# A change to a kernel

A Trainium2 kernel in raw Bass. Each change is traced through the code before it is run; then its result is given, and at the end why.

## The inputs

From the reference program:

~~~python
kernel_name = 'mk_macaron_d2_jaxref_r8_868f95'
~~~

The reference program's inputs, by name, type and shape:

~~~text
L0_attn_src: float32 [1, 2048, 128]
L0_attn_Wq: float32 [128, 1024]
L0_attn_bq: float32 [1024]
L0_attn_Wk: float32 [128, 1024]
L0_attn_bk: float32 [1024]
L0_attn_Wv: float32 [128, 1024]
L0_attn_bv: float32 [1024]
L0_attn_Wo: float32 [1024, 128]
L0_attn_bo: float32 [128]
L0_attn_W1: float32 [128, 512]
L0_attn_b1: float32 [512]
L0_attn_W2: float32 [512, 128]
L0_attn_b2: float32 [128]
L0_attn_g1: float32 [128]
L0_attn_be1: float32 [128]
L0_attn_g2: float32 [128]
L0_attn_be2: float32 [128]
L0_ffn_w_gate: float32 [352, 128]
L0_ffn_w_up: float32 [352, 128]
L0_ffn_w_down: float32 [128, 352]
L1_attn_Wk: float32 [128, 128]
L1_attn_bk: float32 [128]
L1_attn_Wv: float32 [128, 512]
L1_attn_bv: float32 [512]
L1_attn_Wf: float32 [512, 128]
L1_attn_bf: float32 [128]
L1_ffn_w1: float32 [128, 512]
L1_ffn_b1: float32 [512]
L1_ffn_w2: float32 [512, 128]
L1_ffn_b2: float32 [128]
~~~

## The kernel

This version passes the check below. Parts that the changes do not touch are left out, as marked.

~~~python
from contextlib import ExitStack
import concourse.bass as bass
from concourse import mybir
F32 = mybir.dt.float32
BF16 = mybir.dt.bfloat16
U32 = mybir.dt.uint32
ALU = mybir.AluOpType
ACT = mybir.ActivationFunctionType
AX_X = mybir.AxisListType.X
P = 128
S = 2048
D = 128
TILES = S // P
HD = 1024
PAIRS = HD // P
FF = 512
FJ = FF // P
GI = 352
GC = [(0, 128), (128, 128), (256, 96)]
BLK = 16
GRP = 256
GROUPS = S // GRP
H = 16
QD = D // H
VD = FF // H
# ... lines 26 to 31 stand in the diff
ROUND = 1.5 * 2.0 ** 22
EXPONENT = 0x7F800000
Q_PART = [0, 0, 1, 1, 0, 2]
K_PART = [0, 1, 0, 1, 2, 0]
COMBOS = len(Q_PART)
MASKED = -(2.0 ** 100)
MAX_ROW = COMBOS * QD
BIAS_K, BIAS_Q, BIAS_O, BIAS_2, BIAS_F2, BIAS_F, BIAS_V, BIAS_END = 0, 1024, 2048, 2176, 2304, 2432, 2560, 3072
def in_turn(*generators):
    left = list(generators)
    while left:
# ... lines 43 to 47 left out
class Steps:
    def __init__(self, engine, semaphore):
        self.engine, self.semaphore, self.n = engine, semaphore, 0
    def did(self, instruction):
        instruction.then_inc(self.semaphore, 1)
        self.n += 1
        return self.n
    def wait(self, n):
        self.engine.wait_ge(self.semaphore, n)
class Bank:
    def __init__(self, view):
        self.view, self.readers = view, []
    def read_by(self, *readers):
        self.readers = list(readers)
    def free(self, pe):
        for semaphore, value in self.readers:
            pe.wait_ge(semaphore, value)
        self.readers = []
def build(nc, A, out):
    ctx = ExitStack()
    with ctx:
        def sb(name, shape, dt=F32):
            return ctx.enter_context(nc.sbuf_tensor(name, shape, dt))
        def sem(name):
            return ctx.enter_context(nc.semaphore(name))
        psum = ctx.enter_context(nc.psum_tensor("psum", [P, 8 * 512], F32))
        def bank(b, n=1):
            return psum[:, 512 * b:512 * (b + n)]
        X = sb("X", [P, TILES, D])
        xe = sb("xe", [P, 2, D])
        ident = sb("ident", [P, P])
# ... lines 79 to 89 left out
        eWk = sb("eWk", [P, D])
        eWv = sb("eWv", [P, FF])
# ... lines 92 to 98 left out
        ebk = sb("ebk", [P, 1])
# ... lines 100 to 119 left out
        arena = sb("arena", [P, ARENA])
        def carver():
            at = [0]
# ... lines 123 to 177 left out
        wzsel = arena[:, AT2 + 2 * P:AT2 + 2 * P + PAIRS * P].rearrange("p (a b) -> p a b", a=PAIRS)
        ce = carver()
        KK = ce([PAIRS, S], BF16)
        QS = [ce([2, PAIRS, CH], BF16), ce([2, PAIRS, CH], BF16)]
        V = ce([TILES, H, VD + 1])
        RING = 6
        pr = ce([RING, CH])
        OT = [ce([CH]), ce([CH])]
        ON = ce([TPC, FF])
        GT = ce([FF])
# ... lines 188 to 200 stand in the diff
        s_wq, s_wt, s_we = sem("weights_quantised"), sem("weights_turned"), sem("weights_copied")
        s_rows = sem("bias_rows_split")
        s_tables = sem("tables_cast")
        s_var = [sem(f"variance_{u}") for u in range(6)]
        s_rstd = [sem(f"rstd_{u}") for u in range(6)]
        s_wrnd = sem("weights_rounded")
        s_xr, s_xq, s_xt, s_xqT = sem("x_rounded"), sem("x_quantised"), sem("x_turned"), sem("x_turned_copied")
        s_gu, s_tanh, s_hid = sem("gate_up"), sem("tanh"), sem("hidden")
        s_hr, s_hq, s_ht, s_hqT = sem("h_rounded"), sem("h_quantised"), sem("h_turned"), sem("h_turned_copied")
        s_down, s_xa = sem("down"), sem("x_after_fp4")
        s_n1, s_n1t, s_n1T = sem("n1"), sem("n1_turned"), sem("n1_turned_copied")
        s_k, s_ke, s_kb, s_g, s_kacc = sem("k"), sem("k_exp"), sem("k_ready"), sem("g"), sem("k_summed")
        s_m = sem("mix_pe")
        s_ma, s_mv = sem("mix_copied_by_act"), sem("mix_made_by_dve")
        s_q, s_qe, s_qt = sem("q"), sem("q_exp"), sem("q_ready")
        s_den, s_z, s_zb, s_qz = sem("den"), sem("z_parts"), sem("z_spread"), sem("q_scaled")
        s_o, s_o1, s_x1, s_x1t, s_x1T = sem("o"), sem("o_read"), sem("x1"), sem("x1_turned"), sem("x1_turned_copied")
        s_ff, s_gel, s_y, s_y1, s_xb = sem("ff"), sem("gelu"), sem("y"), sem("y_read"), sem("x_after_attn")
        s_xd, s_xdt, s_xdT = sem("xd"), sem("xd_turned"), sem("xd_turned_copied")
        s_rh, s_relu, s_yd, s_xf = sem("rh"), sem("relu"), sem("yd"), sem("x_after_relu")
        s_xe, s_xet, s_xeT = sem("xe"), sem("xe_turned"), sem("xe_turned_copied")
        s_xp = sem("x_plus_xe")
        s_kp, s_kpc, s_v, s_vc = sem("kp"), sem("kp_copied"), sem("v"), sem("v_copied")
        s_pt, s_ptd, s_kk = sem("parts"), sem("parts_stored"), [sem(f"kk_loaded_{c}") for c in range(CHUNKS)]
# ... lines 225 to 231 stand in the diff
        s_out = sem("stored")
        banks = [Bank(bank(b)) for b in range(8)]
        def blocks(x, nb):
            return x.rearrange("p (a b) -> p a b", b=BLK) if nb * BLK == x.shape[1] else x
        def spread(s, nb):
            return s.unsqueeze(2).to_broadcast([P, nb, BLK])
        def units(T):
            w = (T + 1) * P
# ... lines 240 to 247 stand in the diff
            return [step for _, _, step in sorted(keyed, key=lambda y: y[:2])]
        def steps_at(i, count, *steps):
            return [(name, i - lag) for name, lag in steps if 0 <= i - lag < count]
        def first_pass():
            out = []
            for i in range(TILES + 7):
                out += steps_at(i, TILES, ("add_stats_n", 4), ("x_stats", 0), ("k_ready", 6), ("n_norm", 4),
                                ("x_turn", 1), ("h_turn", 3), ("g", 7), ("n_turn", 5))
                out += [("quotients", i, i - 2, TILES)]
                out += steps_at(i, TILES, ("gate_up", 1), ("down", 3), ("k", 5))
            return out
        def second_pass():
            out = []
            for i in range(GROUPS + 7):
                a = steps_at(i, GROUPS, ("q0", 0), ("z0", 1), ("z1", 1), ("q1", 0), ("x1_turn", 2), ("z2", 1),
                             ("z3", 1), ("ff0", 2), ("den", 0), ("out_add", 1), ("ff1", 2), ("out_norm", 1),
                             ("y_add", 2), ("y_norm", 2))
                b = []
                for k in (2 * i - 6, 2 * i - 5):
                    if k < 0:
                        continue
                    n = TILES + k
                    b += [(name, TILES + t) for name, t in steps_at(
                        k, TILES, ("d_add", 6), ("add_stats_d", 4), ("x_stats", 0), ("d_norm", 4), ("x_turn", 1),
                        ("d_turn", 5), ("h_turn", 3))]
                    b += [("quotients", n, n - 2, 2 * TILES)]
# ... lines 274 to 299 stand in the diff
                put(u + AV_LAG, "values", u)
                if kb == TPC * (c + 1) - 1:
                    pair = PAIRS * c + hp
                    put(u + AV_LAG, "copy_pair", pair)
                    put(u + AV_LAG + 2, "turn_pair", pair)
                    if hp == PAIRS - 1:
                        end = u + AV_LAG
                        put(end + 3, "gelu", c)
                        for j in range(TPC):
                            t = TPC * c + j
                            put(end + 4 + 2 * j, "turn_g", t)
                            put(end + 5 + 2 * j, "wf", t)
                            first = end + (13 + 12 * j if c + 1 < CHUNKS else 6 + 2 * j)
                            gap = 2 if c + 1 < CHUNKS else 1
                            for k, name in enumerate(("f_stats", "d_norm", "d_turn", "d_hidden", "d_out", "d_add")):
                                put(first + gap * k, name, 2 * TILES + t)
            out = []
            for u in sorted(at):
                maxes = [x for x in at[u] if x[0] == "max"]
                others = [x for x in at[u] if x[0] != "max"]
# ... lines 320 to 326 stand in the diff
                    ready.append(x)
# ... lines 328 to 338 stand in the diff
                    steps[kind](*args)
        def tile(n):
            return n % TILES
        def bank_gu(n):
            return 0 if n < TILES else 4
        def bank_xt(n):
# ... lines 345 to 350 stand in the diff
        block = ctx.enter_context(nc.Block())
        @block.sync
        def _(sp):
            sp.dma_start(ident[:, :], A["c_ident"]).then_inc(s_ld["x"], 16)
            for q in range(4):
                sp.dma_start(X[:, 4 * q:4 * q + 4, :],
                             A["L0_attn_src"][0, 512 * q:512 * q + 512, :].rearrange("(t p) d -> p t d", p=P)
                             ).then_inc(s_ld["x"], 16)
            for name, t, rows in (("eWk", eWk, A["L1_attn_Wk"]), ("eWv", eWv, A["L1_attn_Wv"]),
                                  ("fW1", fW1, A["L1_ffn_w1"])):
                sp.dma_start(t[:, :], rows).then_inc(s_ld["e"], 16)
            for t, rows in ((eWf, A["L1_attn_Wf"]), (fW2, A["L1_ffn_w2"])):
                sp.dma_start(t[:, :, :], rows.rearrange("(j p) n -> p j n", p=P)).then_inc(s_ld["e"], 16)
            sp.dma_start(fb1[:, :], A["L1_ffn_b1"]).then_inc(s_ld["e"], 16)
            sp.dma_start(ebk[:, :], A["L1_attn_bk"].rearrange("(p a) -> p a", a=1)).then_inc(s_ld["e"], 16)
            def store_parts(c):
                sp.wait_ge(s_pt, TPC * (c + 1))
                q = slice(CH * c, CH * c + CH)
                for part in range(3):
                    sp.dma_start(scr[part, :, :, q].rearrange("k p s -> p k s"), parts[:, part, :, :]
                                 ).then_inc(s_ptd, 16)
                sp.wait_ge(s_ptd, 48 * (c + 1))
                if c == 0:
                    sp.wait_ge(s_att, 4)
                for par in range(2):
                    for n in range(COMBOS):
                        rows = slice(64 * par + QD * n, 64 * par + QD * n + QD)
# ... lines 378 to 383 stand in the diff
                        rows = slice(64 * par + QD * n, 64 * par + QD * n + QD)
# ... lines 385 to 414 stand in the diff
            me = Steps(pool, s_pool)
            v = nc.gpsimd
            def rstd(u, n, t):
                pool.wait_ge(s_var[u], n)
                v.tensor_tensor(rs[:, u, t:t + 1], ve[:, u, t:t + 1], mhalf[:, :], ALU.pow).then_inc(s_rstd[u], 1)
            def to_fp4(x, m, scale, nb, rounded, n, quantised):
                pool.wait_ge(rounded, n)
                k = me.did(v.tensor_tensor(x, x, m, ALU.subtract))
                me.wait(k)
# ... lines 424 to 429 left out
            v.tensor_copy(identb[:, :], ident[:, :]).then_inc(s_tables, 1)
# ... lines 431 to 442 left out
            def sum_k(t):
# ... lines 444 to 446 left out
                v.tensor_tensor(KACC, KACC, Kb[t % 2], ALU.add).then_inc(s_kacc, 1)
            def gain(u, src, dst, g, last):
# ... lines 449 to 452 left out
                me.wait(k)
                if u == 2:
                    v.tensor_tensor(dst, src, bb, ALU.add).then_inc(last, 1)
                    return
                k = me.did(v.tensor_tensor(src, src, bb, ALU.add))
                me.wait(k)
                v.tensor_tensor(dst, dst, src, ALU.add).then_inc(last, 1)
# ... lines 460 to 469 left out
            def y_norm(g):
                gain(3, z2[g % 2], X[:, 2 * g:2 * g + 2, :], g, s_xb)
                if g == GROUPS - 1:
                    pool.wait_ge(s_y, GROUPS)
                    v.memset(V[:, :, :, VD], 1.0).then_inc(s_att, 1)
                    for qs in QS:
                        v.memset(qs.rearrange("p a b c -> p (a b c)").bitcast(U32), 0).then_inc(s_att, 1)
            def e_norm(t):
                pool.wait_ge(s_xe, t + 1)
                v.tensor_tensor(X[:, t, :], X[:, t, :], xe[:, t % 2, :], ALU.add).then_inc(s_xp, 1)
            follow(x_stats=x_stats, quotients=quotients, add_stats_n=lambda t: rstd(1, t + 1, t), g=sum_k,
                   out_add=out_add, out_norm=out_norm, y_add=y_add, y_norm=y_norm,
                   add_stats_d=lambda n: rstd(4, n - TILES + 1, tile(n)), e_stats=lambda t: rstd(5, t + 1, t),
                   e_norm=e_norm, f_stats=lambda n: rstd(4, n - TILES + 1, tile(n)))
        @block.scalar
        def _(act):
            v = nc.scalar
            for k, name in enumerate(("L0_ffn_w_gate", "L0_ffn_w_up")):
                if k == 0:
                    act.wait_ge(s_set, 1)
                act.dma_start(wr[:, 3 * D * k:3 * D * k + 2 * D].rearrange("p (j n) -> p j n", j=2),
                              A[name][0:256, :].rearrange("(j p) n -> p j n", p=P)).then_inc(s_ld["wr"], 16)
                act.dma_start(wr[0:96, 3 * D * k + 2 * D:3 * D * k + 3 * D], A[name][256:GI, :]
                              ).then_inc(s_ld["wr"], 16)
            act.dma_start(wr[:, 6 * D:6 * D + GI], A["L0_ffn_w_down"]).then_inc(s_ld["wr"], 16)
            for name, at, n in (("L0_attn_bk", BIAS_K, HD), ("L0_attn_bq", BIAS_Q, HD), ("L0_attn_bo", BIAS_O, D),
                                ("L0_attn_b2", BIAS_2, D), ("L1_ffn_b2", BIAS_F2, D), ("L1_attn_bf", BIAS_F, D),
                                ("L1_attn_bv", BIAS_V, FF)):
                act.dma_start(wrow[0:1, at:at + n], A[name].rearrange("(a n) -> a n", a=1)).then_inc(s_ld["row"], 16)
            for t, name in ((wmask[:, 0, :], "c_mask_qk"), (wmask[:, 1, :], "c_mask_kq"), (wzsel, "c_zsel")):
                act.dma_start(t, A[name]).then_inc(s_ld["table"], 16)
            act.dma_start(same_head[:, :], A["c_same_head"]).then_inc(s_ld["const"], 16)
            act.dma_start(head_of[:, :, :], A["c_head_of"]).then_inc(s_ld["const"], 16)
            for t, name in ((Wk, "Wk"), (Wq, "Wq"), (Wv, "Wv"), (W1, "W1")):
                act.dma_start(t, A["L0_attn_" + name]).then_inc(s_ld["b"], 16)
            for t, name in ((Wo, "Wo"), (W2, "W2")):
                act.dma_start(t, A["L0_attn_" + name].rearrange("(j p) n -> p j n", p=P)).then_inc(s_ld["b"], 16)
            act.dma_start(b1[:, :], A["L0_attn_b1"]).then_inc(s_ld["b"], 16)
            act.dma_start(bvb, A["L0_attn_bv"].partition_broadcast(P)).then_inc(s_ld["b"], 16)
            for n, name in enumerate(("g1", "be1", "g2", "be2")):
                act.dma_start(gains[:, n, :], A["L0_attn_" + name].partition_broadcast(P)).then_inc(s_ld["b"], 16)
            act.wait_ge(s_wt, 1)
            for k in range(2):
                v.copy(WguT[:, k, :], bank(k)[:, 0:GI]).then_inc(s_we, 1)
            v.copy(WdT[:, 0:2, :], bank(2)[:, 0:2 * P].rearrange("p (a b) -> p a b", a=2)).then_inc(s_we, 1)
            v.copy(WdT[0:96, 2, :], bank(2)[0:96, 2 * P:3 * P]).then_inc(s_we, 1)
            def x_copy(n):
# ... lines 517 to 519 left out
                v.copy(xqT[:, n % 2, :], bank(bank_xt(n))[:, 0:P]).then_inc(s_xqT, 1)
            def h_copy(n):
# ... lines 522 to 525 left out
                v.copy(hqT[:, n % 2, 0:2, :], b[:, 0:2 * P].rearrange("p (a b) -> p a b", a=2)).then_inc(s_hqT, 1)
                v.copy(hqT[0:96, n % 2, 2, :], b[0:96, 2 * P:3 * P]).then_inc(s_hqT, 1)
# ... lines 528 to 532 left out
            def n_copy(t):
                act.wait_ge(s_n1t, t + 1)
                v.copy(XNT[:, P * t:P * t + P], bank(6)[:, P:2 * P]).then_inc(s_n1T, 1)
            def k_exp(t):
# ... lines 537 to 539 left out
                v.activation(Eb[t % 2], bank(2, 2), ACT.Exp, bias=mone[:, 0:1]).then_inc(s_ke, 1)
            def mix():
                act.wait_ge(s_g, TILES)
                v.copy(Gs, bank(4, 2)).then_inc(s_ma, 1)
                act.wait_ge(s_m, 3)
                v.copy(KVT.rearrange("p a b -> p (a b)"), bank(2, 2)).then_inc(s_ma, 1)
                act.wait_ge(s_m, 4)
                v.copy(Mw.rearrange("p a b -> p (a b)"), bank(0, 2)).then_inc(s_ma, 1)
            def q_exp(g, hf):
# ... lines 549 to 551 left out
                v.activation(Eb[hf], bank(0, 2), ACT.Exp, bias=mone[:, 0:1]).then_inc(s_qe, 1)
            def x1_copy(g):
# ... lines 554 to 556 left out
                v.copy(x1T[g % 2], bank(3)[:, 0:GRP]).then_inc(s_x1T, 1)
            def gelu_ff(g, k):
# ... lines 559 to 561 left out
                for j in (2 * k, 2 * k + 1):
                    v.activation(HT[g % 2][:, j, :], bank(2)[:, GRP * (j % 2):GRP * (j % 2) + GRP],
                                 ACT.Gelu, bias=b1[:, j:j + 1]).then_inc(s_gel, 1)
            def d_copy(n):
# ... lines 566 to 569 left out
                v.copy(xdT[:, n % 2, :], bank(bank_d(n))[:, 0:P]).then_inc(s_xdT, 1)
            def d_relu(n):
# ... lines 572 to 576 left out
                    act.wait_ge(s_yd, m - 1)
                for j in range(FJ):
                    v.activation(rh[:, n % 2, j, :], bank(bank_d(n))[:, P * j:P * j + P], ACT.Relu,
                                 bias=fb1[:, j:j + 1]).then_inc(s_relu, 1)
            def e_turn(t):
                act.wait_ge(s_xet, t + 1)
                if t == 0:
# ... lines 584 to 597 stand in the diff
                act.wait_ge(s_st, n + 1)
# ... lines 599 to 604 stand in the diff
                v.activation(o, o, ACT.Gelu).then_inc(s_og, 1)
            def g_copy(n):
                act.wait_ge(s_gt, n + 1)
                if n:
                    act.wait_ge(s_wf, n)
                v.copy(GT, bank(7)).then_inc(s_gtc, 1)
# ... lines 611 to 617 stand in the diff
            me = Steps(dve, s_dve)
            v.memset(wr, 0.0).then_inc(s_set, 1)
            v.memset(mhalf[:, :], -0.5).then_inc(s_set, 1)
            v.memset(mone[:, :], -1.0).then_inc(s_set, 1)
            v.memset(onesb[:, :], 1.0).then_inc(s_set, 1)
            v.memset(ones1[:, :], 1.0).then_inc(s_set, 1)
            v.memset(bias_rows[:, :], 0.0).then_inc(s_set, 1)
            v.memset(KACC, 0.0).then_inc(s_set, 1)
            def quantise(x, y, m, s, nb, rounded):
# ... lines 627 to 630 left out
                me.wait(k)
                k = me.did(v.tensor_scalar(s[:, 0, :], s[:, 1, :], 1.0 / 6.0, 1e-12, ALU.mult, ALU.max))
                yield
                me.wait(k)
                k = me.did(v.reciprocal(s[:, 2, :], s[:, 0, :]))
                yield
                me.wait(k)
# ... lines 638 to 640 left out
                me.wait(k)
                k = me.did(v.tensor_scalar(m.bitcast(U32), y.bitcast(U32), EXPONENT, None, ALU.bitwise_and))
                yield
                me.wait(k)
                k = me.did(v.tensor_scalar(m, m, 1.0, ROUND, ALU.max, ALU.mult))
                yield
                me.wait(k)
                v.tensor_tensor(y, y, m, ALU.add).then_inc(rounded, 1)
# ... lines 649 to 656 left out
            me.wait(k)
            dve.wait_ge(s_set, 6)
            k = me.did(v.tensor_copy(rowb, row))
            me.wait(k)
            v.tensor_copy(bias_rows[0:1, :], rowb).then_inc(s_rows, 1)
            k = me.did(v.tensor_tensor(row2, row, rowb, ALU.subtract))
            me.wait(k)
            k = me.did(v.tensor_copy(rowb, row2))
            me.wait(k)
            v.tensor_copy(bias_rows[32:33, :], rowb).then_inc(s_rows, 1)
            k = me.did(v.tensor_tensor(row, row2, rowb, ALU.subtract))
            me.wait(k)
            v.tensor_copy(bias_rows[64:65, :], row).then_inc(s_rows, 1)
            def stats(u, t, x):
                k = me.did(v.bn_stats(st[:, u, t, :], x))
                yield
                me.wait(k)
                k = me.did(v.bn_aggr(mv[:, u, t, :], st[:, u, t, :]))
                yield
                me.wait(k)
                v.tensor_scalar(ve[:, u, t:t + 1], mv[:, u, t, 1:2], LN_EPS, None, ALU.add).then_inc(s_var[u], 1)
# ... lines 678 to 687 left out
            def x_to_fp4(n):
# ... lines 689 to 691 left out
                me.wait(k)
# ... lines 693 to 695 left out
            def h_to_fp4(n):
# ... lines 697 to 701 left out
                me.wait(k)
# ... lines 703 to 716 left out
            def add_down(n):
                t = tile(n)
                dve.wait_ge(s_down, n + 1)
                v.scalar_tensor_tensor(out=X[:, t, :], in0=bank(bank_ht(n))[:, 384:512], scalar=0.5,
                                       in1=X[:, t, :], op0=ALU.mult, op1=ALU.add).then_inc(s_xa, 1)
# ... lines 722 to 725 left out
            def n_norm(t):
                normed(1, t + 1, t, XN1[:, t, :], X[:, t, :]).then_inc(s_n1, 1)
# ... lines 728 to 734 left out
            def mix():
# ... lines 736 to 738 left out
                v.tensor_copy(ksc, bank(6)[:, 0:PAIRS]).then_inc(s_mv, 1)
# ... lines 740 to 748 left out
                me.wait(k)
# ... lines 750 to 762 left out
            def z_parts(g):
                dve.wait_ge(s_den, g + 1)
                k = me.did(v.tensor_scalar(den[0:H, :], bank(3)[0:H, 0:GRP], ATT_EPS, None, ALU.add))
                me.wait(k)
# ... lines 767 to 771 left out
                me.wait(k)
                v.tensor_copy(zp[g % 2][0:H, :], rz[0:H, :]).then_inc(s_z, 1)
                dve.wait_ge(s_z, 3 * g + 1)
                k = me.did(v.tensor_tensor(rzr[0:H, :], rz[0:H, :], zp[g % 2][0:H, :], ALU.subtract))
                me.wait(k)
                k = me.did(v.tensor_copy(zt[0:H, :], rzr[0:H, :]))
                me.wait(k)
                v.tensor_copy(zp[g % 2][32:32 + H, :], zt[0:H, :]).then_inc(s_z, 1)
                k = me.did(v.tensor_tensor(rzr2[0:H, :], rzr[0:H, :], zt[0:H, :], ALU.subtract))
                me.wait(k)
                v.tensor_copy(zp[g % 2][64:64 + H, :], rzr2[0:H, :]).then_inc(s_z, 1)
            def out_add(g):
# ... lines 784 to 787 left out
                v.tensor_tensor(zz, bank(3)[:, 0:GRP].rearrange("p (a b) -> p a b", a=2),
                                XN1[:, 2 * g:2 * g + 2, :], ALU.add).then_inc(s_o1, 1)
# ... lines 790 to 795 left out
            def y_add(g):
# ... lines 797 to 800 left out
                v.tensor_tensor(zz, bank(3)[:, GRP:2 * GRP].rearrange("p (a b) -> p a b", a=2),
                                x1[g % 2], ALU.add).then_inc(s_y1, 1)
                dve.wait_ge(s_y1, 3 * g + 1)
                in_turn(*[stats(3, 2 * g + a, zz[:, a, :]) for a in range(2)])
            def y_norm(g):
# ... lines 806 to 808 left out
                if g == GROUPS - 1:
                    dve.wait_ge(s_xb, GROUPS)
                    dve.wait_ge(s_y, GROUPS)
                    v.memset(KK.rearrange("p a b -> p (a b)").bitcast(U32), 0x3F803F80).then_inc(s_att, 1)
# ... lines 813 to 820 left out
            def d_norm(n):
# ... lines 822 to 824 left out
                normed(4, m + 1, tile(n), xd[:, n % 2, :], X[:, tile(n), :]).then_inc(s_xd, 1)
            def d_add(n):
                m, t = n - TILES, tile(n)
                dve.wait_ge(s_yd, m + 1)
                v.scalar_tensor_tensor(out=X[:, t, :], in0=bank(bank_d(n))[:, P:2 * P], scalar=0.5,
                                       in1=X[:, t, :], op0=ALU.mult, op1=ALU.add).then_inc(s_xf, 1)
            def e_stats(t):
                dve.wait_ge(s_xf, t + 1)
                in_turn(stats(5, t, X[:, t, :]))
            def e_norm(t):
                if t >= 2:
                    dve.wait_ge(s_xet, t - 1)
                    dve.wait_ge(s_xp, t - 1)
                normed(5, t + 1, t, xe[:, t % 2, :], X[:, t, :]).then_inc(s_xe, 1)
            def split(t):
                s, c, j = t % 2, t // TPC, t % TPC
                a = slice(P * j, P * j + P)
                dve.wait_ge(s_xeT, t + 1)
                dve.wait_ge(s_kpc, t + 1)
                if j == 0 and c:
                    dve.wait_ge(s_ptd, 48 * c)
                k = me.did(v.tensor_copy(parts[:, 0, :, a], qkf[s]))
                me.wait(k)
                k = me.did(v.tensor_tensor(qkr[s], qkf[s], parts[:, 0, :, a], ALU.subtract))
                me.wait(k)
                k = me.did(v.tensor_copy(parts[:, 1, :, a], qkr[s]))
                me.wait(k)
                k = me.did(v.tensor_tensor(qkr[s], qkr[s], parts[:, 1, :, a], ALU.subtract))
# ... lines 853 to 878 stand in the diff
                    dve.wait_ge(s_ott, n - 1)
                if n == 0:
                    dve.wait_ge(s_ot0, 2)
                for par in range(2):
                    r = slice(64 * par, 64 * par + VD + 1)
                    v.tensor_copy(OT[n % 2][r, :], bank(5 + n % 2)[r, :]).then_inc(s_ot, 1)
            def norm_pair(n):
                c, hp = n // PAIRS, n % PAIRS
                dve.wait_ge(s_ott, n + 1)
                o = bank(7).rearrange("p (j a f) -> p j a f", a=2, f=64)
                k = me.did(v.reciprocal(orz[:, n % 2, :, :], o[:, :, :, VD]))
                if hp == 0 and c:
                    dve.wait_ge(s_gt, TPC * c)
                me.wait(k)
                v.tensor_tensor(ON[:, :, 2 * VD * hp:2 * VD * hp + 2 * VD].rearrange("p j (a f) -> p j a f", a=2),
                                o[:, :, :, 0:VD], orz[:, n % 2, :, :].unsqueeze(3).to_broadcast([P, TPC, 2, VD]),
                                ALU.mult).then_inc(s_on, 1)
            def add_wf(n):
                dve.wait_ge(s_wf, n + 1)
                dve.wait_ge(s_xp, n + 1)
                v.tensor_tensor(X[:, n, :], bank(7)[:, 0:P], X[:, n, :], ALU.add).then_inc(s_xg, 1)
            follow(x_stats=x_stats, quotients=quotients, add_stats_n=add_stats_n, n_norm=n_norm, k_ready=k_ready,
                   mix=mix, q0=lambda g: q_ready(g, 0), q1=lambda g: q_ready(g, 1), den=z_parts,
# ... lines 902 to 908 stand in the diff
            mm, B = nc.tensor.matmul, banks
            def bias(o, at, n, start=True):
                mm(o, onesb[:, 0:P], bias_rows[:, at:at + n], start=start, stop=False, skip_group_check=True)
            pe.wait_ge(s_ld["x"], 16 * 5)
            pe.wait_ge(s_wq, 1)
            for k in range(2):
                for j in range(3):
                    nc.tensor.transpose(bank(k)[:, P * j:P * j + P], wr[:, 3 * D * k + D * j:3 * D * k + D * j + D],
                                        ident[:, :])
            for j, (o, w) in enumerate(GC):
                last = nc.tensor.transpose(bank(2)[0:w, P * j:P * j + P], wr[:, 6 * D + o:6 * D + o + w], ident[:, :])
# ... lines 920 to 922 left out
            def x_turn(n):
# ... lines 924 to 926 left out
                nc.tensor.transpose(bank(b)[:, 0:P], xv[:, n % 2, :], ident[:, :]).then_inc(s_xt, 1)
# ... lines 928 to 957 left out
            def n_turn(t):
                pe.wait_ge(s_n1, t + 1)
                B[6].free(pe)
                nc.tensor.transpose(bank(6)[:, P:2 * P], XN1[:, t, :], ident[:, :]).then_inc(s_n1t, 1)
# ... lines 962 to 981 left out
            def mix():
# ... lines 983 to 1012 left out
            def queries(g, hf):
                for b in (0, 1):
                    B[b].free(pe)
                for j in range(4 * hf, 4 * hf + 4):
# ... lines 1017 to 1019 left out
                    last = mm(o, Wq[:, P * j:P * j + P], XNT[:, GRP * g:GRP * g + GRP], start=False, stop=True,
                              skip_group_check=True)
# ... lines 1022 to 1082 left out
            def d_turn(n):
# ... lines 1084 to 1086 left out
                nc.tensor.transpose(bank(b)[:, 0:P], xd[:, n % 2, :], ident[:, :]).then_inc(s_xdt, 1)
                B[b].read_by((s_xdT, m + 1))
            def d_hidden(n):
# ... lines 1090 to 1098 left out
                B[b].read_by((s_relu, FJ * (m + 1)))
            def d_out(n):
                m, b = n - TILES, bank_d(n)
                pe.wait_ge(s_relu, FJ * (m + 1))
                B[b].free(pe)
                bias(bank(b)[:, P:2 * P], BIAS_F2, D)
                for j in range(FJ):
                    last = mm(bank(b)[:, P:2 * P], rh[:, n % 2, j, :], fW2[:, j, :], start=False,
                              stop=(j == FJ - 1), skip_group_check=True)
                last.then_inc(s_yd, 1)
# ... lines 1109 to 1132 stand in the diff
                    pe.wait_ge(s_mxd, mx_n[0] - 1)
# ... lines 1134 to 1140 stand in the diff
                              skip_group_check=True)
# ... lines 1142 to 1159 stand in the diff
                    B[n % 3].free(pe)
                o = bank(n % 3)
                last = mm(o[:, off:CH], KK[:, hp, P * kb:P * kb + P], QS[c % 2][:, n % 2, hp, off:CH],
                          start=True, stop=(kb < TPC * c), skip_group_check=True)
                if kb >= TPC * c:
                    last = mm(o[:, off:off + P], identb[:, :], mask_kq[:, :], start=False, stop=True,
                              skip_group_check=True)
                last.then_inc(s_st, 1)
            def values(u):
# ... lines 1169 to 1176 stand in the diff
                pe.wait_ge(s_p, 2 * u + 2)
                for par in range(2):
                    n = 2 * u + par
                    mm(bank(5 + pair % 2)[64 * par:64 * par + VD + 1, off:CH], V[:, kb, 2 * hp + par, :],
                       pr[:, n % RING, 0:CH - off], start=(kb == 0), stop=end, skip_group_check=True
                       ).then_inc(s_av, 1)
                if end:
                    B[5 + pair % 2].read_by((s_ot, 2 * (pair + 1)))
            def turn_pair(n):
# ... lines 1186 to 1191 left out
            def turn_g(n):
                pe.wait_ge(s_og, n // TPC + 1)
# ... lines 1194 to 1199 left out
            def wf(n):
# ... lines 1201 to 1207 left out
            follow(x_turn=x_turn, gate_up=gate_up, h_turn=h_turn, down=down, n_turn=n_turn, k=k, g=g, mix=mix,
# ... lines 1209 to 1212 left out
                   e_k=e_k, e_v=e_v, max=max_scores, turn_max=turn_max, turn_pair=turn_pair, turn_g=turn_g,
                   wf=wf, scores=scores, values=values)
# ... lines 1215 to 1254 left out
~~~

## The check

Each version is built for the chip and then run in the instruction-level simulator with its race detector on. The run must end, and the outputs must be finite and agree with the reference within bounds. A version can fail by a data race, a semaphore race, a deadlock, NaN or inf, wrong values, a read of memory that it has not written, or a refusal by the build. The simulator fills memory that was never written with NaN and refuses most reads of bytes that still belong to an earlier tile.

## Change 1, to the kernel above

~~~diff
--- before.py
+++ after.py
@@ -26,6 +26,10 @@
 CH = 512
 CHUNKS = S // CH
 TPC = CH // P
+GP = 2
+GH = 2 * GP
+MGROUPS = CHUNKS * PAIRS // GP
+E_AHEAD = 2 * TPC
 LN_EPS = 1e-5
 ATT_EPS = 1e-6
 TIE = 1.0 - 2.0 ** -23
@@ -188,13 +192,12 @@
         qkf = [ce([2, P]), ce([2, P])]
         qkr = [ce([2, P]), ce([2, P])]
         parts = ce([3, 2, CH], BF16)
-        MXP = ce([TPC, H, CHUNKS])
-        MXN = ce([TPC, H])
-        mrem = ce([CH])
+        MXP = ce([TPC, GH, CHUNKS])
+        MXH = ce([TPC, GH], BF16)
+        MXS = ce([TPC, GH, 2])
         mp = ce([2, CH], BF16)
         orz = ce([2, TPC, 2])
         scr = nc.dram_tensor("scr_parts", [3, 2, P, S], BF16).ap()
-        scm = nc.dram_tensor("scr_max", [2, H, S], BF16).ap()
         s_ld = {k: sem("ld_" + k) for k in ("x", "wr", "row", "table", "const", "b", "e")}
         s_set = sem("set")
         s_dve, s_pool, s_act = sem("dve_steps"), sem("pool_steps"), sem("act_steps")
@@ -225,7 +228,7 @@
         s_qs = [sem("qs_loaded_0"), sem("qs_loaded_1")]
         s_att, s_ot0 = sem("att_set"), sem("o_set")
         s_mx, s_mxd, s_mxn, s_mt, s_mp = sem("mx"), sem("mx_reduced"), sem("mx_row"), sem("mx_turned"), sem("mx_parts")
-        s_mpd, s_mq = sem("mx_stored"), [sem(f"mx_loaded_{c}") for c in range(CHUNKS)]
+        s_mq = [sem("mx_loaded_0"), sem("mx_loaded_1")]
         s_st, s_p, s_av = sem("scores"), sem("probs"), sem("av")
         s_ot, s_ott, s_on, s_og = sem("o_copied"), sem("o_turned"), sem("o_normed"), sem("o_gelu")
         s_gt, s_gtc, s_wf, s_xg = sem("g_turned"), sem("g_turned_copied"), sem("wf"), sem("x_after_causal")
@@ -240,8 +243,10 @@
             return [(a, min(a + 512, w)) for a in range(0, w, 512)]
         SEQ = [(c, hp, kb) for c in range(CHUNKS) for hp in range(PAIRS) for kb in range(TPC * (c + 1))]
         FIRST_U = [PAIRS * TPC * c * (c + 1) // 2 for c in range(CHUNKS + 1)]
-        MAXES = {c: [(h, j, m) for h in range(H) for j in range(TPC) for m in range(len(units(TPC * c + j)))]
-                 for c in range(CHUNKS)}
+        GROUP_U = [FIRST_U[g * GP // PAIRS] + g * GP % PAIRS * TPC * (g * GP // PAIRS + 1) for g in range(MGROUPS)]
+        MAXES = [[(g, h, j, m) for h in range(GH) for j in range(TPC)
+                  for m in range(len(units(TPC * (g * GP // PAIRS) + j)))] for g in range(MGROUPS)]
+        MAX_LEAD = 7
         AV_LAG = 2
         def merged(*lists):
             keyed = [((k + 0.5) / len(x), n, step) for n, x in enumerate(lists) for k, step in enumerate(x)]
@@ -274,26 +279,50 @@
                     b += [(name, TILES + t) for name, t in steps_at(
                         k, TILES, ("d_hidden", 5), ("gate_up", 1), ("down", 3), ("d_out", 5))]
                 out += merged(a, b)
-            return out
-        def keys_and_values():
+            cut = 1 + out.index(("y_norm", GROUPS - 1))
+            early = keys_and_values(0, E_AHEAD)
+            late = []
+            last = {t: ("d_add", TILES + t) for t in range(TILES)}
+            done = set(out[:cut])
+            rest = out[cut:]
+            pace = len(early) / len(rest)
+            owed = 0.0
+            for x in rest:
+                late.append(x)
+                done.add(x)
+                owed += pace
+                while owed >= 1 and early:
+                    if early[0][0] == "e_stats" and last[early[0][1]] not in done:
+                        break
+                    late.append(early.pop(0))
+                    owed -= 1
+            return out[:cut] + late + early
+        def keys_and_values(first, end):
             out = []
-            for i in range(TILES + 4):
-                out += steps_at(i, TILES, ("e_stats", 0), ("e_norm", 1), ("e_turn", 2), ("e_k", 3), ("e_v", 3),
-                                ("split", 3))
+            for i in range(first, end + 3):
+                for name, lag in (("e_stats", 0), ("e_norm", 1), ("e_turn", 2), ("e_k", 3), ("e_v", 3), ("split", 3)):
+                    if first <= i - lag < end:
+                        out.append((name, i - lag))
+                        if name == "split" and (i - lag) % TPC == TPC - 1:
+                            c = (i - lag) // TPC
+                            out += [("store_parts", c), ("load_queries", c)]
             return out
         def causal():
             at = {}
             def put(u, *step):
                 at.setdefault(u, []).append(step)
             for c in range(CHUNKS):
-                u0, n = FIRST_U[c], FIRST_U[c + 1] - FIRST_U[c]
-                if c + 1 < CHUNKS:
-                    todo = MAXES[c + 1]
-                    lo, hi = (8 if c else 0), int(0.9 * n)
-                    for k, x in enumerate(todo):
-                        put(u0 + lo + (hi - lo) * k // len(todo), "max", c + 1, *x)
-                    put(u0 + hi, "row_max", c + 1)
-                    put(u0 + hi + 1, "turn_max", c + 1)
+                if c >= 2:
+                    lo, hi = FIRST_U[c - 2] + (20 if c == 2 else 64), GROUP_U[PAIRS // GP * c - 1] - MAX_LEAD - 12
+                    steps = keys_and_values(TPC * c, TPC * c + TPC)
+                    for k, x in enumerate(steps):
+                        put(lo + (hi - lo) * k // len(steps), *x)
+            for g in range(2, MGROUPS):
+                lo, hi = (GROUP_U[g - 1] - MAX_LEAD, GROUP_U[g] - MAX_LEAD)
+                for k, x in enumerate(MAXES[g]):
+                    put(lo + (hi - lo) * k // len(MAXES[g]), "max", *x)
+                put(hi - 1, "row_max", g)
+                put(hi, "turn_max", g)
             for u, (c, hp, kb) in enumerate(SEQ):
                 put(u, "scores", 2 * u)
                 put(u, "scores", 2 * u + 1)
@@ -320,7 +349,8 @@
                 out += merged(others, maxes)
             ready, held = [], []
             for x in out:
-                if x[0] == "d_add" or x[0] in ("turn_max", "turn_pair", "turn_g", "wf", "d_turn", "d_hidden", "d_out"):
+                if x[0] == "d_add" or x[0] in ("turn_max", "turn_pair", "turn_g", "wf", "d_turn", "d_hidden", "d_out",
+                                             "e_turn", "e_k", "e_v"):
                     ready += held
                     held = []
                 if x[0] != "d_add":
@@ -328,11 +358,10 @@
                 if x[0] == "d_out":
                     held.append(("d_add", x[1]))
             return ready + held
-        prepared = keys_and_values()
-        cut = prepared.index(("split", TPC - 1)) + 12
-        PLAN = (first_pass() + [("mix",)] + second_pass() + prepared[:cut]
-                + merged(prepared[cut:], [("max", 0, *x) for x in MAXES[0]]) + [("row_max", 0), ("turn_max", 0)]
-                + causal())
+        PLAN = first_pass() + [("mix",)] + second_pass()
+        for g in range(2):
+            PLAN += [("max", *x) for x in MAXES[g]] + [("row_max", g), ("turn_max", g)]
+        PLAN += causal()
         def follow(**steps):
             for kind, *args in PLAN:
                 if kind in steps:
@@ -345,6 +374,10 @@
             return 6
         def bank_ht(n):
             return 7 if n < TILES else 6
+        def bank_e(t):
+            return 0 if t < E_AHEAD else 7
+        def bank_v(t):
+            return 1 if t < E_AHEAD else 7
         def bank_d(n):
             t = n - 2 * TILES
             return 7 if t < TILES - TPC else (7, 3, 4, 5)[t % TPC]
@@ -378,6 +411,8 @@
                         k = scr[K_PART[n], 1].rearrange("(a b r) s -> b r a s", b=2, r=QD)
                         sp.dma_start(KK[rows, :, q], k[par, :, :, q]).then_inc(s_kk[c], 16)
             def load_queries(c):
+                if c >= 2:
+                    sp.wait_ge(s_st, 2 * FIRST_U[c - 1])
                 q = slice(CH * c, CH * c + CH)
                 for par in range(2):
                     for n in range(COMBOS):
@@ -385,30 +420,22 @@
                         src = scr[Q_PART[n], 0].rearrange("(a b r) s -> b r a s", b=2, r=QD)
                         sp.dma_start(QS[c % 2][rows, par, :, :], src[par, :, :, q]).then_inc(s_qs[c % 2], 16)
                     if c >= 2:
-                        sp.dma_start(QS[c % 2][64 * par + MAX_ROW:64 * par + MAX_ROW + 2, par, :, :], A["c_zero"].bitcast(BF16)
-                                     ).then_inc(s_qs[c % 2], 16)
-            def load_maxima(c):
-                q = slice(CH * c, CH * c + CH)
-                sp.wait_ge(s_mp, 2 * (c + 1))
-                sp.dma_start(scm[:, :, q].rearrange("a h s -> h a s"), mp[0:H, :, :]).then_inc(s_mpd, 16)
-                sp.wait_ge(s_mpd, 16 * (c + 1))
-                for par in range(2):
-                    src = scm.rearrange("k (a b) s -> b k a s", b=2)
-                    sp.dma_start(QS[c % 2][64 * par + MAX_ROW:64 * par + MAX_ROW + 2, par, :, :], src[par, :, :, q]
-                                 ).then_inc(s_mq[c], 16)
-            for c in range(CHUNKS):
-                store_parts(c)
-                if c < 2:
-                    load_queries(c)
-            load_maxima(0)
-            load_maxima(1)
-            for c in range(2, CHUNKS):
-                sp.wait_ge(s_st, 2 * FIRST_U[c - 1])
-                load_queries(c)
-                load_maxima(c)
-            for t in range(TILES):
-                sp.wait_ge(s_xf, TILES + t + 1)
-                sp.dma_start(out[0, P * t:P * t + P, :], X[:, t, :]).then_inc(s_out, 16)
+                        sp.dma_start(QS[c % 2][64 * par + MAX_ROW:64 * par + MAX_ROW + 2, par, :, :],
+                                     A["c_zero"].bitcast(BF16)).then_inc(s_qs[c % 2], 16)
+            def load_maxima(g):
+                c = g * GP // PAIRS
+                sp.wait_ge(s_mp, g + 1)
+                for h in range(GH):
+                    hp, par = (g * GP % PAIRS) + h // 2, h % 2
+                    r = 64 * par + MAX_ROW
+                    sp.dma_start(QS[c % 2][r:r + 2, par, hp, :], mp[2 * h:2 * h + 2, g % 2, :]
+                                 ).then_inc(s_mq[g % 2], 16)
+            def store(n):
+                m, t = n - TILES, tile(n)
+                if m >= TILES:
+                    sp.wait_ge(s_xf, m + 1)
+                    sp.dma_start(out[0, P * t:P * t + P, :], X[:, t, :]).then_inc(s_out, 16)
+            follow(store_parts=store_parts, load_queries=load_queries, turn_max=load_maxima, d_add=store)
             sp.wait_ge(s_out, 16 * TILES)
         @block.gpsimd
         def _(pool):
@@ -584,14 +611,14 @@
                     act.wait_ge(s_att, 4)
                 if t >= 2:
                     act.wait_ge(s_pt, t - 1)
-                v.copy(qkf[t % 2][:, 0, :], bank(5)[:, 0:P]).then_inc(s_xeT, 1)
+                v.copy(qkf[t % 2][:, 0, :], bank(bank_e(t))[:, 0:P]).then_inc(s_xeT, 1)
             def e_k(t):
                 act.wait_ge(s_kp, t + 1)
-                v.activation(qkf[t % 2][:, 1, :], bank(5)[:, P:2 * P], ACT.Identity, bias=ebk[:, 0:1]
+                v.activation(qkf[t % 2][:, 1, :], bank(bank_e(t))[:, P:2 * P], ACT.Identity, bias=ebk[:, 0:1]
                              ).then_inc(s_kpc, 1)
             def e_v(t):
                 act.wait_ge(s_v, t + 1)
-                v.copy(V[:, t, :, 0:VD], bank(6).rearrange("p (h d) -> p h d", h=H)).then_inc(s_vc, 1)
+                v.copy(V[:, t, :, 0:VD], bank(bank_v(t)).rearrange("p (h d) -> p h d", h=H)).then_inc(s_vc, 1)
             def exponentials(n):
                 c, hp, kb = SEQ[n // 2]
                 off = P * max(kb - TPC * c, 0)
@@ -599,6 +626,11 @@
                 if n >= RING:
                     act.wait_ge(s_av, n - RING + 1)
                 v.activation(pr[:, n % RING, 0:CH - off], bank(n % 3)[:, off:CH], ACT.Exp).then_inc(s_p, 1)
+            def max_copy(g):
+                act.wait_ge(s_mt, g + 1)
+                if g >= 2:
+                    act.wait_ge(s_mq[g % 2], 16 * GH * (g // 2))
+                v.copy(mp[0:2 * GH, g % 2, :], bank(7)[0:2 * GH, :]).then_inc(s_mp, 1)
             def gelu(c):
                 act.wait_ge(s_on, PAIRS * (c + 1))
                 o = ON.rearrange("p a b -> p (a b)")
@@ -611,7 +643,7 @@
             follow(x_turn=x_copy, gate_up=tanh, h_turn=h_copy, n_turn=n_copy, k=k_exp, mix=mix,
                    q0=lambda g: q_exp(g, 0), q1=lambda g: q_exp(g, 1), x1_turn=x1_copy,
                    ff0=lambda g: gelu_ff(g, 0), ff1=lambda g: gelu_ff(g, 1), d_turn=d_copy, d_hidden=d_relu,
-                   e_turn=e_turn, e_k=e_k, e_v=e_v, scores=exponentials, gelu=gelu, turn_g=g_copy)
+                   e_turn=e_turn, e_k=e_k, e_v=e_v, scores=exponentials, gelu=gelu, turn_g=g_copy, turn_max=max_copy)
         @block.vector
         def _(dve):
             v = nc.vector
@@ -853,26 +885,22 @@
                 me.wait(k)
                 v.tensor_copy(parts[:, 2, :, a], qkr[s]).then_inc(s_pt, 1)
             mx_n = [0]
-            def take_max(c, h, j, m):
-                lo, hi = units(TPC * c + j)[m]
+            def take_max(g, h, j, m):
+                lo, hi = units(TPC * (g * GP // PAIRS) + j)[m]
                 dve.wait_ge(s_mx, mx_n[0] + 1)
                 v.tensor_reduce(MXP[:, j, h, m:m + 1], bank(3 + mx_n[0] % 2)[:, 0:hi - lo], AX_X, ALU.max
                                 ).then_inc(s_mxd, 1)
                 mx_n[0] += 1
-            def row_max(c):
+            def row_max(g):
+                c = g * GP // PAIRS
                 dve.wait_ge(s_mxd, mx_n[0])
-                if c:
-                    dve.wait_ge(s_mt, c)
-                v.tensor_reduce(MXN, MXP[:, :, :, 0:c + 1], AX_X, ALU.max, negate=True).then_inc(s_mxn, 1)
-            def split_max(c):
-                dve.wait_ge(s_mt, c + 1)
-                if c:
-                    dve.wait_ge(s_mpd, 16 * c)
-                v.tensor_copy(mp[0:H, 0, :], bank(7)[0:H, :]).then_inc(s_mp, 1)
-                dve.wait_ge(s_mp, 2 * c + 1)
-                k = me.did(v.tensor_tensor(mrem[0:H, :], bank(7)[0:H, :], mp[0:H, 0, :], ALU.subtract))
-                me.wait(k)
-                v.tensor_copy(mp[0:H, 1, :], mrem[0:H, :]).then_inc(s_mp, 1)
+                if g:
+                    dve.wait_ge(s_mt, g)
+                k = me.did(v.tensor_reduce(MXS[:, :, :, 0], MXP[:, :, :, 0:c + 1], AX_X, ALU.max, negate=True))
+                me.wait(k)
+                k = me.did(v.tensor_copy(MXH, MXS[:, :, :, 0]))
+                me.wait(k)
+                v.tensor_tensor(MXS[:, :, :, 1], MXS[:, :, :, 0], MXH, ALU.subtract).then_inc(s_mxn, 1)
             def copy_pair(n):
                 dve.wait_ge(s_av, 2 * (1 + max(u for u, x in enumerate(SEQ) if PAIRS * x[0] + x[1] == n)))
                 if n >= 2:
@@ -902,7 +930,7 @@
                    z0=lambda g: q_scale(g, 0), z1=lambda g: q_scale(g, 1), z2=lambda g: q_scale(g, 2),
                    z3=lambda g: q_scale(g, 3), out_add=out_add, out_norm=out_norm, y_add=y_add, y_norm=y_norm,
                    add_stats_d=add_stats_d, f_stats=f_stats, d_norm=d_norm, d_add=d_add, e_stats=e_stats,
-                   e_norm=e_norm, split=split, max=take_max, row_max=row_max, turn_max=split_max,
+                   e_norm=e_norm, split=split, max=take_max, row_max=row_max,
                    copy_pair=copy_pair, turn_pair=norm_pair, wf=add_wf)
         @block.tensor
         def _(pe):
@@ -1109,24 +1137,28 @@
                 B[b].read_by((s_xf, m + 1))
             def e_turn(t):
                 pe.wait_ge(s_xe, t + 1)
-                B[5].free(pe)
-                nc.tensor.transpose(bank(5)[:, 0:P], xe[:, t % 2, :], ident[:, :]).then_inc(s_xet, 1)
-                B[5].read_by((s_xeT, t + 1))
+                b = bank_e(t)
+                B[b].free(pe)
+                nc.tensor.transpose(bank(b)[:, 0:P], xe[:, t % 2, :], ident[:, :]).then_inc(s_xet, 1)
+                B[b].read_by((s_xeT, t + 1))
             def e_k(t):
                 pe.wait_ge(s_xeT, t + 1)
-                B[5].free(pe)
-                mm(bank(5)[:, P:2 * P], eWk[:, :], qkf[t % 2][:, 0, :], start=True, stop=True).then_inc(s_kp, 1)
-                B[5].read_by((s_kpc, t + 1))
+                b = bank_e(t)
+                B[b].free(pe)
+                mm(bank(b)[:, P:2 * P], eWk[:, :], qkf[t % 2][:, 0, :], start=True, stop=True).then_inc(s_kp, 1)
+                B[b].read_by((s_kpc, t + 1))
             def e_v(t):
-                B[6].free(pe)
-                bias(bank(6), BIAS_V, FF)
-                mm(bank(6), qkf[t % 2][:, 0, :], eWv[:, :], start=False, stop=True, skip_group_check=True
+                b = bank_v(t)
+                B[b].free(pe)
+                bias(bank(b), BIAS_V, FF)
+                mm(bank(b), qkf[t % 2][:, 0, :], eWv[:, :], start=False, stop=True, skip_group_check=True
                    ).then_inc(s_v, 1)
-                B[6].read_by((s_vc, t + 1))
+                B[b].read_by((s_vc, t + 1))
             mx_n = [0]
-            def max_scores(c, h, j, m):
+            def max_scores(g, h, j, m):
+                c = g * GP // PAIRS
                 lo, hi = units(TPC * c + j)[m]
-                if (h, j, m) == (0, 0, 0):
+                if (g * GP % PAIRS, h, j, m) == (0, 0, 0, 0):
                     pe.wait_ge(s_kk[c], 16 * 2 * COMBOS)
                     pe.wait_ge(s_qs[c % 2], 16 * 2 * (COMBOS + (COMBOS + 1) * (c // 2)))
                 if mx_n[0] >= 2:
@@ -1134,7 +1166,8 @@
                 else:
                     B[3 + mx_n[0] % 2].free(pe)
                 o = bank(3 + mx_n[0] % 2)
-                last = mm(o[:, 0:hi - lo], QS[c % 2][:, h % 2, h // 2, P * j:P * j + P], KK[:, h // 2, lo:hi],
+                last = mm(o[:, 0:hi - lo], QS[c % 2][:, h % 2, g * GP % PAIRS + h // 2, P * j:P * j + P],
+                          KK[:, g * GP % PAIRS + h // 2, lo:hi],
                           start=True, stop=(m < c), skip_group_check=True)
                 if m == c:
                     last = mm(o[:, hi - lo - P:hi - lo], identb[:, :], mask_qk[:, :], start=False, stop=True,
@@ -1142,18 +1175,20 @@
                 last.then_inc(s_mx, 1)
                 mx_n[0] += 1
                 B[3 + (mx_n[0] - 1) % 2].read_by((s_mxd, mx_n[0]))
-            def turn_max(c):
-                pe.wait_ge(s_mxn, c + 1)
+            def turn_max(g):
+                pe.wait_ge(s_mxn, g + 1)
                 B[7].free(pe)
                 for j in range(TPC):
-                    last = nc.tensor.transpose(bank(7)[0:H, P * j:P * j + P], MXN[:, j, :], ident[:, :])
+                    last = nc.tensor.transpose(bank(7)[0:2 * GH, P * j:P * j + P],
+                                               MXS[:, j, :, :].rearrange("p h k -> p (h k)"), ident[:, :])
                 last.then_inc(s_mt, 1)
-                B[7].read_by((s_mp, 2 * (c + 1)))
+                B[7].read_by((s_mp, g + 1))
             def scores(n):
                 c, hp, kb = SEQ[n // 2]
                 off = P * max(kb - TPC * c, 0)
-                if (hp, kb, n % 2) == (0, 0, 0):
-                    pe.wait_ge(s_mq[c], 32)
+                if (hp % GP, kb, n % 2) == (0, 0, 0):
+                    g = (PAIRS * c + hp) // GP
+                    pe.wait_ge(s_mq[g % 2], 16 * GH * (g // 2 + 1))
                 if n >= 3:
                     pe.wait_ge(s_p, n - 2)
                 else:
@@ -1169,8 +1204,8 @@
                 c, hp, kb = SEQ[u]
                 off = P * max(kb - TPC * c, 0)
                 pair = PAIRS * c + hp
-                if u == 0:
-                    pe.wait_ge(s_vc, TILES)
+                if (hp, kb) == (0, 0):
+                    pe.wait_ge(s_vc, TPC * (c + 1))
                 if kb == 0:
                     B[5 + pair % 2].free(pe)
                 end = kb == TPC * (c + 1) - 1
~~~

### Trace

1. The diff hunk by hunk.
- Constants: GP=2 pairs per group, GH=4 heads, MGROUPS=16, E_AHEAD=8.
- Buffers: MXP becomes [4,4,4], MXH and MXS are new, and MXN, mrem and DRAM scm go.
- Semaphores: s_mpd goes, and s_mq becomes two semaphores by group parity.
- Plan: GROUP_U, MAXES per group, second_pass interleaving early keys, keys_and_values with SP steps, causal placement, the d_add hold list and PLAN.
- Banks: bank_e 0/7 and bank_v 1/7.
- SP: load_queries, load_maxima per group, store, and a follow call.
- ACT: bank choice and a new max_copy.
- DVE: take_max and row_max per group; split_max is removed.
- PE: e_turn, e_k, e_v, max_scores, turn_max, scores and values waits.

2. Space and shapes. MXP shrinks from 256 to 64 floats, and MXN (64 floats) and mrem (512 floats) go. MXH and MXS add 16 bf16 and 32 floats, so the carve shrinks. The transpose input `MXS[:, j, :, :].rearrange("p h k -> p (h k)")` is [128,8] contiguous, and its output is bank(7)[0:8,128]. Row 2h is the negative maximum and row 2h+1 the residual. `mp[2 * h:2 * h + 2, g % 2, :]` matches the two-row destination. ACT reading PSUM and writing bf16 to SBUF is legal, and no DMA touches PSUM.

3. Could s_mq be met by another group's increments? Each group adds 4×16=64. For g=2, max_copy waits `s_mq[g % 2], 16 * GH * (g // 2)`, which is 64, before it raises s_mp; SP issues load 2 only after `s_mp, g + 1`. Increments of g and g+2 therefore never overlap, and the scores wait of 64*(g//2+1) counts whole groups. The same wait protects the mp slot from being overwritten.

4. Are zeroed maximum rows ordered before the maxima written there? For c=2, s_qs must reach 32*(6+7)=416, and the DMAs give 192+224=416. max_scores waits on it before the first matmul of g=8, and load_maxima(8) follows that matmul through s_mx, s_mxn, s_mt and s_mp. The Trainium skill's DMA page says queue order alone would not order two DMAs; this chain does. Reuse of QS[0] is closed by `sp.wait_ge(s_st, 2 * FIRST_U[c - 1])`, 64 for c=2.

5. Key steps and deadlock. FIRST_U=[0,32,96,192,320]. For c=2 lo is 20 and hi is GROUP_U[7]-19=80-19=61, before max group 8 starts at 73. For c=3 the range is 96 to 149, before 161. load_queries(2) falls near u=60, after u=31 gave s_st 64; load_queries(3) falls after u=95 gave 192. Each printed wait points back in the common plan. The early e_stats guard tests `last[early[0][1]] not in done`, so s_xf precedes it. The hold list gained e_turn, e_k and e_v, so a pending d_add is issued before PE asks for bank 7.

6. Banks. Tiles 0 to 7 use banks 0 and 1, and every reader is recorded through read_by; `B[n%3].free` for the first three scores covers them. Tiles 8 to 15 use bank 7 through the same free/read_by pairs. values now waits `s_vc, TPC * (c + 1)`, and e_v of that chunk lies earlier in the plan. Whether the second-pass buffers overlap qkf or parts in the arena lies in omitted lines.

7. Is row_max(g) after all of its maxima? Maxima go to `lo + (hi - lo) * k // len(MAXES[g])`, whose last value is hi-1, and row_max goes to `put(hi - 1, "row_max", g)`: the same u. The removed placement had row_max at u0+hi, one past the last maximum. Within one u, `out += merged(others, maxes)` spreads both lists by fraction, and row_max is a member of others.

8. Run g=2: lo=1, hi=9, 16 maxima, two per u. At u=8 others is row_max(2), values(6), scores 16, scores 17, with keys .125, .375, .625, .875; the maxima have .25 and .75. row_max comes first, so (h3,j2) and (h3,j3) still hold group 1. DVE's `dve.wait_ge(s_mxd, mx_n[0])` counts only maxima already issued, so it does not hold row_max for the later two.

9. Is a stale maximum visible? It is only a shift: the ones column of V and `v.reciprocal(orz...)` divide it away. A neighbouring head's finite maximum would normally be harmless, so steady groups need not fail.

10. Run g=4, the first with two units: lo=17, hi=25, 32 maxima, four per u. At u=24 come (3,2,0), (3,2,1), (3,3,0), (3,3,1). Others there are one key step (k=3 of 26), row_max, values, two scores, so row_max has key .3 and the maxima .125, .375, .625, .875. Only (3,2,0) precedes it. row_max reads `MXP[:, :, :, 0:c + 1]`, columns 0 and 1. MXP[:,2,3,1] and MXP[:,3,3,1] have no earlier writer under that name, since groups 0 to 3 write only m=0. Group 8 meets the same with column 2: the last three maxima, (3,3,0..2), share u=88.

11. What do those bytes hold? MXP begins 136192 bytes into the ce carve if ce starts at arena zero. The earlier carves are left out, so either older finite data or the NaN fill may stand there. If NaN got through the negated maximum, it would go into MXS. Old finite data of moderate size would cancel as in step 9.

12. Does the late maximum also race with load_maxima? PE issues max_scores at u=hi-1 and turn_max at u=hi; the Trainium skill's tensor page has matmuls completing in program order. The s_mt, s_mp and DMA chain then follows those reads of QS. No race arises.

13. Weighing. The semaphores, banks and DMA order close on printed waits. The one fault is row_max running before its last maxima, certain in the plan, with elements of MXP unwritten under that name at groups 4, 8 and probably 12. Stale maxima alone cancel in the softmax; the unwritten columns decide. The likeliest failure is NaN through those columns; a pass remains possible if the arena holds small old values there.

Verdict before the run: it produces NaN or inf (chance of passing: 42 in 100).

### Result

The version read memory that it had not written, or went out of bounds.

~~~text
RuntimeError: Attempt to read data for sbuf tensor arena (id: 49) accessed memory that's partially uninitialized
~~~

## Trying a fix

Steps 7, 8 and 10 found this: `row_max` runs before its last maxima. The partly uninitialized `arena` read is likely `MXP[:, :, :, 0:c + 1]` at group 4. Maxima must end at `hi - 2`; moving `row_max` to `hi` would put it at the same step as the next group's maxima.

~~~diff
--- before.py
+++ after.py
@@ -321,5 +321,5 @@
                 lo, hi = (GROUP_U[g - 1] - MAX_LEAD, GROUP_U[g] - MAX_LEAD)
                 for k, x in enumerate(MAXES[g]):
-                    put(lo + (hi - lo) * k // len(MAXES[g]), "max", *x)
+                    put(lo + (hi - 1 - lo) * k // len(MAXES[g]), "max", *x)
                 put(hi - 1, "row_max", g)
                 put(hi, "turn_max", g)
~~~

The largest index is now `hi - 2`, so `row_max` at `hi - 1` shares its step with no maximum, and the next group's maxima start at `hi`, after it. Every column read is then written first. Group 2 has 16 maxima over seven steps, which still fits. The remaining risk is an arena overlap or a bank order in omitted lines that the early stop hid, since key preparation now overlaps the second pass. Chance of passing: 77 in 100.

The patched version passed the check.

The pass confirms that ending the maxima at `hi - 2` removes the unwritten read; it does not show separately that stale maxima would cancel, nor was the patched version run on a chip. The patch cures the fault for groups 2 to 15 and keeps the change whole. It gives up only the overlap of maxima with the other steps at `hi - 1`. The printed plan shows no other group with this fault: groups 0 and 1 list all maxima before `row_max`. The "must" of the try is too strict: a merge that keeps `row_max` after the maxima of its group at `hi - 1` would order them too.

## Why change 1 failed

The rule comes from the plan's code: entries at one u are ordered by their fractional places in the two lists that `merged(others, maxes)` interleaves, not by what they depend on, and a wait on `mx_n[0]` covers only the maxima already listed. Before the change, `put(u0 + hi, "row_max", c + 1)` stood at least one u after the last maximum. On a chip (not run) the row maximum would take stale or arbitrary bytes. A finite modest shift cancels through `v.reciprocal`, but arbitrary bytes may not.

The trace in hindsight. The cause was reached; the manner of failure was not. Step 13 expected "NaN through those columns", but the checker refused the read itself, before any NaN could be carried on.

Steps 7, 8 and 10 decided it, and they hold.

Step 11 rested on left-out carves: "either older finite data or the NaN fill". The message settles that some bytes read were unwritten. The patched version's pass is in keeping with the closings of steps 3 to 6. It has no late maximum, so it does not test step 12. Step 9's cancellation remains untested.

To carry over. When a consumer is placed in a generated plan at the same position as its last producers, compute the merge order, for ordinary groups and for the first that uses new columns, and check whether the wait counts all producers or only those already issued.
